# A change to a kernel

A Trainium2 kernel in raw Bass for eight cores. Each change is traced through the code before it is run; then its result is given, and at the end why.

## The inputs

From the reference program:

~~~python
kernel_name = 'mk_sandwich_d1_jaxref_1024_ee0b01'
def setup_inputs(seed: int = 0):
    np.random.seed(seed)
    _w = jnp.asarray
    def _L0_attn_setup():
        import jax, jax.numpy as jnp
        import numpy as np
        DIM = 1024
        def _circ_conv(x, key):
            D = x.shape[-1]
            return jnp.fft.irfft(jnp.fft.rfft(x, axis=-1) * jnp.fft.rfft(key), n=D, axis=-1)
        def _circ_corr(x, key):
            D = x.shape[-1]
            return jnp.fft.irfft(jnp.fft.rfft(x, axis=-1) * jnp.conj(jnp.fft.rfft(key)), n=D, axis=-1)
        key = jax.random.key(seed)
        k0, k1, k2 = jax.random.split(key, 3)
        B, T, D = (4, 2048, DIM)
        x = jax.random.normal(k0, (B, T, D), dtype=jnp.float32)
        bind_key = jax.random.normal(k1, (D,), dtype=jnp.float32) * 0.02
        unbind_key = jax.random.normal(k2, (D,), dtype=jnp.float32) * 0.02
        gate = jnp.ones((1,), dtype=jnp.float32)
        decay = jnp.asarray(0.9, dtype=jnp.float32)
        return {'x': x, 'bind_key': bind_key, 'unbind_key': unbind_key, 'gate': gate, 'decay': decay}
    _L0_attn_in = _L0_attn_setup()
    def _L0_ffn_setup():
        import jax, jax.numpy as jnp
        import numpy as np
        DIM = 1024
        HIDDEN = 3072
        SCALE = 1.0 / 127.0
        def _dequant(w_int, dtype):
            return w_int.astype(dtype) * jnp.asarray(SCALE, dtype)
        key = jax.random.key(seed)
        k_x, k_g, k_u, k_d = jax.random.split(key, 4)
        x = jax.random.normal(k_x, (4, 2048, DIM), dtype=jnp.float32)
        w_gate = jax.random.randint(k_g, (HIDDEN, DIM), -127, 128, dtype=jnp.int32)
        w_up = jax.random.randint(k_u, (HIDDEN, DIM), -127, 128, dtype=jnp.int32)
        w_down = jax.random.randint(k_d, (DIM, HIDDEN), -127, 128, dtype=jnp.int32)
        return {'x': x, 'w_gate': w_gate, 'w_up': w_up, 'w_down': w_down}
    _L0_ffn_in = _L0_ffn_setup()
    _d = {
        "L0_attn_x": _L0_attn_in["x"],
        "L0_attn_bind_key": _L0_attn_in["bind_key"],
        "L0_attn_unbind_key": _L0_attn_in["unbind_key"],
        "L0_attn_gate": _L0_attn_in["gate"],
        "L0_attn_decay": _L0_attn_in["decay"],
        "L0_ffn_w_gate": _L0_ffn_in["w_gate"],
        "L0_ffn_w_up": _L0_ffn_in["w_up"],
        "L0_ffn_w_down": _L0_ffn_in["w_down"],
    }
    _x0 = _d["L0_attn_x"]
    _d["L0_attn_x"] = jax.random.normal(jax.random.fold_in(jax.random.key(seed), 1), (8, 2048, 1024), dtype=_x0.dtype)
    del _x0
    return _d
~~~

## The kernel

This version passes the check below. Lines that stand in the diff are not repeated here, as marked.

~~~python
import numpy as np
from contextlib import ExitStack
import concourse.bass as bass
import concourse.mybir as mybir
from concourse.bass_utils import run_bass_kernel_spmd
F32 = mybir.dt.float32
F16 = mybir.dt.float16
BF16 = mybir.dt.bfloat16
I32 = mybir.dt.int32
AF = mybir.ActivationFunctionType
ALU = mybir.AluOpType
TN = 16
ND = 8
NH = 24
NSLOT = 3
EPS = 1e-5
INV_D = 1.0 / 1024.0
INV127 = 1.0 / 127.0
class Prog:
    def __init__(self, nc, es):
        self.nc, self.es = nc, es
        self.q = {k: [] for k in ("tensor", "vector", "scalar", "gpsimd", "sync")}
        self.sem, self.val, self.seen = {}, {}, {}
        for k in ("tensor", "vector", "scalar", "gpsimd"):
            self.new_sem(k)
    def new_sem(self, name):
        self.sem[name] = self.es.enter_context(self.nc.semaphore("s_" + name))
        self.val[name] = 0
    def wait(self, eng, *toks):
        for tok in toks:
            if tok is None:
                continue
            if isinstance(tok, list):
                self.wait(eng, *tok)
                continue
            name, v = tok
            if self.seen.get((eng, name), 0) >= v:
                continue
            self.seen[(eng, name)] = v
            self.q[eng].append(lambda e, s=self.sem[name], v=v: e.wait_ge(s, v))
    def put(self, eng, fn, *toks, sig=True):
        self.wait(eng, *toks)
        if not sig:
            self.q[eng].append(fn)
            return None
        self.val[eng] += 1
        self.q[eng].append(lambda e, f=fn, s=self.sem[eng]: f(e).then_inc(s, 1))
        return (eng, self.val[eng])
    def dma(self, eng, out, in_, name, *toks):
        if name not in self.sem:
            self.new_sem(name)
        self.wait(eng, *toks)
        self.val[name] += 16
        self.q[eng].append(lambda e, o=out, i=in_, s=self.sem[name]: e.dma_start(out=o, in_=i).then_inc(s, 16))
        return (name, self.val[name])
# ... lines 56 to 64 stand in the diff
    wdt = nc.dram_tensor("wdt", [128, NH * 1024], I32, kind="ExternalInput")
    out = nc.dram_tensor("out", [TN, 128, 1024], F32, kind="ExternalOutput")
    es = ExitStack()
    P = Prog(nc, es)
    top = [16512]
    def at(name, cols, dt, nbytes, off=None):
        if off is None:
            off = top[0]
            top[0] += (nbytes + 31) // 32 * 32
        return nc.alloc_sbuf_tensor_at(name, [128, cols], dt, offset=off), off
    X = [at(f"x{t}", 1024, F32, 4096)[0] for t in range(TN)]
    X2T, _ = at("x2t", 8192, BF16, 16384)
    H, HOFF = [], []
    for e in range(NH):
        h, o = at(f"h{e}", 1024, BF16, 2048)
        H.append(h)
        HOFF.append(o)
    WD, _ = at("wd", NH * 1024, BF16, NH * 2048)
    WGU, WOFF = [], []
    for i in range(NSLOT):
        wt, o = at(f"wgu{i}", 2048, BF16, 4096)
        WGU.append(wt)
        WOFF.append(o)
    V = [at(f"v{i}", 1024, F32, 4096)[0] for i in range(2)]
    X2S, _ = at("x2s", 1024, BF16, 2048)
    SIL = [at(f"sil{i}", 512, BF16, 1024)[0] for i in range(2)]
    G, _ = at("g", 1408, BF16, 2816)
    PW, _ = at("pw", 512, F32, 2048)
    L, _ = at("l", 512, F16, 1024)
    IDN, _ = at("idn", 128, BF16, 256)
    STA, _ = at("sta", 12 * 8, F32, 48 * 8)
# ... lines 96 to 111 stand in the diff
    X2S1, _ = at("x2s1", 1024, BF16, 2048, HOFF[4])
    ps = lambda n, cols, dt: es.enter_context(nc.psum_tensor(n, [128, cols], dt))
# ... lines 114 to 148 stand in the diff
    sq = [None] * TN
    lna = [None] * TN
    x1 = [None] * TN
    c2 = [None] * TN
    sqx = [None] * TN
    ln2 = [None] * TN
# ... lines 155 to 202 stand in the diff
            off = (512 * fc - 128 * a) % 1024
# ... lines 204 to 210 stand in the diff
            retr[t], ln1[t], x1[t - 2] if t >= 2 else None)
# ... lines 212 to 240 stand in the diff
            lna[t], sq[t])
# ... lines 242 to 254 stand in the diff
        old = (x2t[t - 2] if t >= 2 else None) if t < 8 else (x2t[t - 1] if t > 8 else sqx[15])
        x2[t] = P.put("scalar", lambda e: e.activation(
            x2_buf(t)[:], X[t][:], AF.Identity, bias=NB3[:, t:t + 1], scale=R3[:, t:t + 1]), ln2[t], old)
    def x2t_mm(t):
        for d in range(ND):
            x2t[t] = P.put("tensor", lambda e, d=d: e.transpose(
                PT[:, 128 * d:128 * d + 128], x2_buf(t)[:, 128 * d:128 * d + 128], IDN[:]),
                x2[t], ld_idn, free["pt"], sig=(d == ND - 1))
    def evt_op(t, eng, *toks):
        dst = X2T[:].rearrange("p (d t) -> p d t", d=ND)[:, :, 128 * (t % 8):128 * (t % 8) + 128]
        src = PT[:].rearrange("p (d t) -> p d t", d=ND)
        if eng == "scalar":
            evt[t] = P.put("scalar", lambda e: e.activation(dst, src, AF.Identity, bias=0.0, scale=1.0), x2t[t], *toks)
        else:
            evt[t] = P.put("vector", lambda e: e.tensor_copy(dst, src), x2t[t], *toks)
        free["pt"] = evt[t]
    wload = [None] * NH
# ... lines 272 to 279 stand in the diff
    SR = [(PA, 0, "pa0"), (PA, 1, "pa1"), (PS, 0, "ps")]
    def sbank(i):
# ... lines 282 to 359 stand in the diff
                yield e, c
# ... lines 361 to 416 stand in the diff
    def down(hf, tl):
        t = 8 * hf + tl
        pair, keys = dnp[tl % 3]
        c = tl // 4
        ends = []
        for fc in range(2):
            for e in range(NH):
                tok = P.put("tensor", lambda e_, fc=fc, e=e: e_.matmul(
                    pair[:, 512 * fc:512 * fc + 512], H[e][:, 128 * tl:128 * tl + 128],
                    WD[:, 1024 * e + 512 * fc:1024 * e + 512 * fc + 512], start=(e == 0), stop=(e == NH - 1)),
                    ht[(hf, e, c)], wd_tok[e // 4], [free[k] for k in keys], sig=(e == NH - 1))
            ends.append(tok)
            if hf == 0 and fc == 0:
                x2t_mm(8 + tl)
                evt_op(8 + tl, "scalar", dn_start)
        dn_end[(hf, tl)] = ends[1]
        P.put("vector", lambda e: e.bn_stats(STA[:, 12 * (t % 8):12 * (t % 8) + 6], pair[:, 0:512]), ends[0], sig=False)
# ... lines 434 to 462 stand in the diff
        down(1, tl)
    P.wait("sync", store)
    with nc.Block() as block:
        @block.sync
        def _(e):
            for f in P.q["sync"]:
                f(e)
        @block.gpsimd
        def _(e):
            for f in P.q["gpsimd"]:
                f(e)
        @block.vector
        def _(e):
            for f in P.q["vector"]:
                f(e)
        @block.scalar
        def _(e):
            for f in P.q["scalar"]:
                f(e)
        @block.tensor
        def _(e):
            for f in P.q["tensor"]:
                f(e)
    es.close()
    return nc
def kernel(L0_attn_x, L0_attn_bind_key, L0_attn_unbind_key, L0_attn_gate, L0_attn_decay,
           L0_ffn_w_gate, L0_ffn_w_up, L0_ffn_w_down):
    x = np.ascontiguousarray(np.asarray(L0_attn_x), dtype=np.float32)
    b = np.asarray(L0_attn_bind_key)
    u = np.asarray(L0_attn_unbind_key)
    gate = np.asarray(L0_attn_gate).reshape(1)
    decay = np.asarray(L0_attn_decay).reshape(())
    wg = np.asarray(L0_ffn_w_gate)
# ... lines 496 to 506 stand in the diff
    wgt = wg.reshape(NH, 128, ND, 128).transpose(0, 3, 2, 1).reshape(NH, 128, 1024)
    wut = wu.reshape(NH, 128, ND, 128).transpose(0, 3, 2, 1).reshape(NH, 128, 1024)
    wgu_h = np.ascontiguousarray(np.concatenate([wgt, wut], axis=2))
    wdt = np.ascontiguousarray(wd.T.reshape(NH, 128, 1024).transpose(1, 0, 2).reshape(128, NH * 1024))
    nc = build_nc()
# ... lines 512 to 518 stand in the diff
    return np.stack([res.results[c]["out"].reshape(2048, 1024) for c in range(8)], axis=0)
~~~

## The check

Each version is built for the chip and then run in the instruction-level simulator with its race detector on. The run must end, and the outputs must be finite and agree with the reference within bounds. A version can fail by a data race, a semaphore race, a deadlock, NaN or inf, wrong values, a read of memory that it has not written, or a refusal by the build. The simulator fills memory that was never written with NaN and refuses most reads of bytes that still belong to an earlier tile.

## Change 1, to the kernel above

~~~diff
--- before.py
+++ after.py
@@ -56,9 +56,9 @@
 def build_nc():
     nc = bass.Bass("TRN2", target_bir_lowering=False)
     xin = nc.dram_tensor("xin", [TN, 128, 1024], F32, kind="ExternalInput")
-    hbi = nc.dram_tensor("hbi", [128, 1920], F32, kind="ExternalInput")
-    hui = nc.dram_tensor("hui", [128, 1024], F32, kind="ExternalInput")
-    csti = nc.dram_tensor("csti", [128, 1536], F16, kind="ExternalInput")
+    hki = nc.dram_tensor("hki", [128, 789], F32, kind="ExternalInput")
+    csti = nc.dram_tensor("csti", [128, 640], F16, kind="ExternalInput")
+    cspi = nc.dram_tensor("cspi", [128, 512], F16, kind="ExternalInput")
     idni = nc.dram_tensor("idni", [128, 128], BF16, kind="ExternalInput")
     scai = nc.dram_tensor("scai", [128, 2], F32, kind="ExternalInput")
     wgu = nc.dram_tensor("wgu", [NH, 128, 2048], I32, kind="ExternalInput")
@@ -96,16 +96,17 @@
     MV, _ = at("mv", 2 * TN, F32, 8 * TN)
     col = lambda n, w=TN: at(n, w, F32, 4 * w)[0]
     SCA, SIG, LND, S8 = col("sca", 2), col("sig", 1), col("lnd", 1), col("s8", 8)
-    NHF, Z = col("nhf", 1), col("z", 1)
-    R1, NMX, NB1 = col("r1"), col("nmx"), col("nb1")
-    SV, SQV, R2, C2 = col("sv"), col("sqv"), col("r2"), col("c2")
+    Z = col("z", 1)
+    R1, NB1, NB1S, NMXS = col("r1"), col("nb1"), col("nb1s"), col("nmxs")
+    SV, SQV, R2, NC2 = col("sv"), col("sqv"), col("r2"), col("nc2")
     SX, SQX, R3, NB3 = col("sx"), col("sqx"), col("r3"), col("nb3")
-    TA, TB, TC = col("ta"), col("tb"), col("tc")
+    MA, TA, MB, TB, GF = col("ma"), col("ta"), col("mb"), col("tb"), col("gf")
     assert top[0] <= 229368, top[0]
     LF, _ = at("lf", 512, F32, 2048, HOFF[0])
-    CST, _ = at("cst", 1536, F16, 3072, HOFF[1])
-    HB, _ = at("hb", 1920, BF16, 3840, WOFF[1])
-    HU, _ = at("hu", 1024, BF16, 2048, WOFF[2])
+    CST, _ = at("cst", 640, F16, 1280, HOFF[1])
+    CSP, _ = at("csp", 512, F16, 1024, HOFF[2])
+    HK, _ = at("hk", 789, BF16, 1578, HOFF[3])
+    WARM, _ = at("warm", 512, BF16, 1024, HOFF[5])
     XH = [[at(f"xh{c}_{i}", 1024, F16, 2048, HOFF[b + i])[0] for i in range(4)] for c, b in enumerate((20, 12, 20, 20))]
     ZT = [at(f"zt{c}", 4096, BF16, 8192, HOFF[b])[0] for c, b in enumerate((16, 8, 16, 16))]
     JNK = [at(f"jnk{i}", 1024, BF16, 2048, HOFF[6 + i])[0] for i in range(2)]
@@ -114,35 +115,43 @@
     PA, PB, PC = ps("pa", 1024, F32), ps("pb", 1024, F32), ps("pc", 1024, F32)
     PS = ps("psc", 512, F32)
     PT = ps("pt", 1024, BF16)
+    ld_hk = P.dma("gpsimd", HK[:], hki[:, :], "hk")
+    ld_sca = P.dma("scalar", SCA[:], scai[:, :], "sca")
     ld_cst = P.dma("scalar", CST[:], csti[:, :], "cst")
-    ld_sca = P.dma("scalar", SCA[:], scai[:, :], "sca")
     ld_idn = P.dma("scalar", IDN[:], idni[:, :], "idn")
-    ld_hu = P.dma("gpsimd", HU[:], hui[:, :], "hu")
-    ld_hb = P.dma("gpsimd", HB[:], hbi[:, :], "hb")
-    ld_x = [P.dma("sync", X[t][:], xin[t, :, :], f"x{t}") for t in range(TN)]
-    ms_nh = P.put("gpsimd", lambda e: e.memset(NHF[:], -0.5))
+    ld_csp = P.dma("scalar", CSP[:], cspi[:, :], "csp")
+    ld_x = []
+    for t in range(TN):
+        ld_x.append(P.dma("sync", X[t][:], xin[t, :, :], f"x{t}", ld_x[t - 3] if t >= 3 else None))
+    ms_w = P.put("vector", lambda e: e.memset(WARM[:], 0.0))
     ms_z = P.put("vector", lambda e: e.memset(Z[:], 0.0))
+    free = {n: None for n in ("pa0", "pa1", "pb0", "pb1", "pc", "ps", "pt")}
+    def warm(n):
+        for i in range(n):
+            free["pb0"] = P.put("tensor", lambda e: e.matmul(
+                PB[:, 0:512], WARM[:, 0:128], WARM[:], start=True, stop=True), ms_w, sig=(i == n - 1))
     t = P.put("scalar", lambda e: e.activation(SIG[:], SCA[:, 0:1], AF.Sigmoid, bias=Z[:], scale=1.0), ld_sca, ms_z)
     t = P.put("vector", lambda e: e.tensor_scalar(SIG[:], SIG[:], 1e-18, None, ALU.max), t)
     t = P.put("scalar", lambda e: e.activation(LND[:], SIG[:], AF.Ln, bias=Z[:], scale=1.0), t)
-    t = P.put("scalar", lambda e: e.activation(LF[:], CST[:, 0:512], AF.Exp, bias=Z[:], scale=LND[:]), t, ld_cst)
-    tk_pw = P.put("scalar", lambda e: e.activation(PW[:], CST[:, 512:1024], AF.Exp, bias=Z[:], scale=LND[:]))
-    tk_l = P.put("vector", lambda e: e.tensor_tensor(L[:], LF[:], CST[:, 1024:1536], ALU.mult), t)
-    t = None
+    tk_lf = P.put("scalar", lambda e: e.activation(LF[:], CST[:, 0:512], AF.Exp, bias=Z[:], scale=LND[:]), t, ld_cst)
+    warm(10)
     for fc in range(2):
         for a in range(ND):
-            t = P.put("tensor", lambda e, fc=fc, a=a: e.matmul(
-                PC[:, 512 * fc:512 * fc + 512], HU[:, 128 * a:128 * a + 128],
-                HB[:, 128 * a + 512 * fc:128 * a + 512 * fc + 512], start=(a == 0), stop=(a == ND - 1)),
-                ld_hu, ld_hb, sig=(a == ND - 1))
-    pe_g = t
+            pe_g = P.put("tensor", lambda e, fc=fc, a=a: e.matmul(
+                PC[:, 512 * fc:512 * fc + 512], HK[:, 135 * fc + a:135 * fc + a + 128],
+                HK[:, 270 + a:270 + a + 512], start=(a == 0), stop=(a == ND - 1)),
+                ld_hk, sig=(a == ND - 1))
+    warm(10)
     P.put("scalar", lambda e: e.activation(G[:, 0:1024], PC[:], AF.Identity, bias=0.0, scale=SCA[:, 1:2]), pe_g)
     tk_g = P.put("scalar", lambda e: e.activation(G[:, 1024:1408], PC[:, 0:384], AF.Identity, bias=0.0, scale=SCA[:, 1:2]))
+    free["pc"] = tk_g
     st = [None] * TN
     ln1 = [None] * TN
+    ln1s = [None] * TN
     xh = [None] * TN
     scan = [[None] * ND for _ in range(4)]
     zt = [[None] * ND for _ in range(4)]
+    zt0 = None
     s8 = [None] * 4
     retr = [None] * TN
     vv = [None] * TN
@@ -155,48 +164,71 @@
     x2 = [None] * TN
     x2t = [None] * TN
     evt = [None] * TN
-    free = {n: None for n in ("pa0", "pa1", "pb0", "pb1", "pc", "ps", "pt")}
-    free["pc"] = tk_g
     def ln_stats(t):
         P.put("vector", lambda e: e.bn_stats(STA[:, 12 * (t % 8):12 * (t % 8) + 6], X[t][:, 0:512]), ld_x[t], sig=False)
         a = P.put("vector", lambda e: e.bn_stats(STA[:, 12 * (t % 8) + 6:12 * (t % 8) + 12], X[t][:, 512:1024]))
         st[t] = P.put("vector", lambda e: e.bn_aggr(MV[:, 2 * t:2 * t + 2], STA[:, 12 * (t % 8):12 * (t % 8) + 12]), a)
-    def power(dst, src, *toks):
-        return P.put("gpsimd", lambda e: e.tensor_tensor(dst, src, NHF[:], ALU.pow), *toks)
     def ts(dst, src, s1, s2, op0, op1, *toks):
         return P.put("gpsimd", lambda e: e.tensor_scalar(dst, src, s1, s2, op0, op1), *toks)
     def ln1_small(t):
         c = slice(t, t + 1)
-        a = ts(TA[:, c], MV[:, 2 * t + 1:2 * t + 2], EPS, 1.0, ALU.add, ALU.mult, st[t])
-        b = ts(NMX[:, c], MV[:, 2 * t:2 * t + 1], -1.0, 1.0, ALU.mult, ALU.mult)
-        a = power(R1[:, c], TA[:, c], a, ms_nh)
-        ln1[t] = ts(NB1[:, c], NMX[:, c], R1[:, c], 1.0, ALU.mult, ALU.mult, a, b)
-    def xhat(t):
+        a = ts(R1[:, c], MV[:, 2 * t + 1:2 * t + 2], EPS, -0.5, ALU.add, ALU.pow, st[t])
+        ln1[t] = ts(NB1[:, c], MV[:, 2 * t:2 * t + 1], R1[:, c], -1.0, ALU.mult, ALU.mult, a)
+    def ln1_shift(t):
+        c = slice(t, t + 1)
+        ts(NMXS[:, c], MV[:, 2 * t:2 * t + 1], -1.0 / 32, 1.0, ALU.mult, ALU.mult)
+        ln1s[t] = ts(NB1S[:, c], NB1[:, c], 1.0 / 32, 1.0, ALU.mult, ALU.mult, ln1[t])
+    def xhat(t, eng="gpsimd"):
         ch, i = t // 4, t % 4
         old = scan[0][ND - 1] if ch == 2 else (scan[2][ND - 1] if ch == 3 else None)
-        xh[t] = P.put("gpsimd", lambda e: e.tensor_scalar(
-            XH[ch][i][:], X[t][:], R1[:, t:t + 1], NB1[:, t:t + 1], ALU.mult, ALU.add), ln1[t], old)
+        if eng == "scalar":
+            xh[t] = P.put("scalar", lambda e: e.activation(
+                XH[ch][i][:], X[t][:], AF.Identity, bias=NB1[:, t:t + 1], scale=R1[:, t:t + 1]), ln1[t], old)
+        else:
+            xh[t] = P.put("gpsimd", lambda e: e.tensor_scalar(
+                XH[ch][i][:], X[t][:], R1[:, t:t + 1], NB1[:, t:t + 1], ALU.mult, ALU.add), ln1[t], old)
     def scan_mm(ch, d, bank, key):
         for sg in range(4):
             scan[ch][d] = P.put("tensor", lambda e, sg=sg: e.matmul(
                 bank[:, 128 * sg:512], XH[ch][sg][:, 128 * d:128 * d + 128], L[:, 0:512 - 128 * sg],
                 start=(sg == 0), stop=(sg == 3), skip_group_check=True),
                 tk_l, xh[4 * ch + sg], free[key], sig=(sg == 3))
-    def scan_ev(ch, d, bank, key, eng="vector"):
+    def scan_ev(ch, d, bank, key):
         dst = ZT[ch][:, 512 * d:512 * d + 512]
         old = retr[3] if ch == 2 else (retr[11] if ch == 3 else None)
-        if ch == 0 and eng == "scalar":
-            zt[ch][d] = P.put("scalar", lambda e: e.activation(dst, bank[:], AF.Identity, bias=0.0, scale=1.0), scan[ch][d])
-        elif ch == 0:
-            zt[ch][d] = P.put("vector", lambda e: e.tensor_copy(dst, bank[:]), scan[ch][d])
-        else:
-            zt[ch][d] = P.put("vector", lambda e: e.scalar_tensor_tensor(
-                dst, PW[:], S8[:, d:d + 1], bank[:], ALU.mult, ALU.add), scan[ch][d], tk_pw, s8[ch - 1], old)
+        zt[ch][d] = P.put("vector", lambda e: e.scalar_tensor_tensor(
+            dst, PW[:], S8[:, d:d + 1], bank[:], ALU.mult, ALU.add), scan[ch][d], tk_pw, s8[ch - 1], old)
         free[key] = zt[ch][d]
         if d == ND - 1 and ch < 3:
-            s8[ch] = P.put("vector", lambda e: e.tensor_copy(
-                S8[:].rearrange("p (d o) -> p d o", o=1),
-                ZT[ch][:].rearrange("p (d t) -> p d t", d=ND)[:, :, 511:512]), zt[ch])
+            s8_op(ch, zt[ch])
+    def s8_op(ch, toks):
+        s8[ch] = P.put("vector", lambda e: e.tensor_copy(
+            S8[:].rearrange("p (d o) -> p d o", o=1),
+            ZT[ch][:].rearrange("p (d t) -> p d t", d=ND)[:, :, 511:512]), toks)
+    def scan_first():
+        for d in range(ND):
+            tok = P.put("tensor", lambda e, d=d: e.matmul(
+                PA[:, 128 * d:128 * d + 128], XH[0][0][:, 128 * d:128 * d + 128], L[:, 0:128],
+                start=True, stop=True), tk_l, xh[0], sig=(d == ND - 1))
+        z = P.put("scalar", lambda e: e.activation(
+            ZT[0][:].rearrange("p (d t) -> p d t", d=ND)[:, :, 0:128], PA[:].rearrange("p (d t) -> p d t", d=ND),
+            AF.Identity, bias=0.0, scale=1.0), tok)
+        free["pa0"] = free["pa1"] = z
+        return z
+    def scan_next(d, bank, key, eng):
+        for sg in range(4):
+            lo, off = (0, 128) if sg == 0 else (128 * sg - 128, 0)
+            tok = P.put("tensor", lambda e, sg=sg, lo=lo, off=off: e.matmul(
+                bank[:, lo:384], XH[0][sg][:, 128 * d:128 * d + 128], L[:, off:off + 384 - lo],
+                start=(sg == 0), stop=(sg == 3), skip_group_check=True),
+                tk_l, xh[sg], free[key], sig=(sg == 3))
+        scan[0][d] = tok
+        dst = ZT[0][:, 512 * d + 128:512 * d + 512]
+        if eng == "scalar":
+            zt[0][d] = P.put("scalar", lambda e: e.activation(dst, bank[:, 0:384], AF.Identity, bias=0.0, scale=1.0), tok)
+        else:
+            zt[0][d] = P.put("vector", lambda e: e.tensor_copy(dst, bank[:, 0:384]), tok)
+        free[key] = zt[0][d]
     def retr_mm(t, fc, pair, keys):
         ch, i = t // 4, t % 4
         for a in range(ND):
@@ -204,7 +236,7 @@
             retr[t] = P.put("tensor", lambda e, a=a, off=off: e.matmul(
                 pair[:, 512 * fc:512 * fc + 512], ZT[ch][:, 512 * a + 128 * i:512 * a + 128 * i + 128],
                 G[:, off:off + 512], start=(a == 0), stop=(a == ND - 1)),
-                zt[ch][a], tk_g, [free[k] for k in keys], sig=(a == ND - 1))
+                zt0 if t == 0 else zt[ch][a], tk_g, [free[k] for k in keys], sig=(a == ND - 1))
     def v_op(t, pair, keys):
         vv[t] = P.put("vector", lambda e: e.scalar_tensor_tensor(
             V[t % 2][:], X[t][:], R1[:, t:t + 1], pair[:], ALU.mult, ALU.add, accum_out=SV[:, t:t + 1]),
@@ -212,29 +244,21 @@
         for k in keys:
             free[k] = vv[t]
     jtok = [None, None, None]
+    jseq = []
     def junk(t):
         i = len(jseq) % 2 if t < 8 else 2
         jseq.append(i)
         return i, (JNK[i] if i < 2 else X2S)
-    jseq = []
     def sq_op(t):
         i, jnk = junk(t)
         jtok[i] = sq[t] = P.put("scalar", lambda e: e.activation(
-            jnk[:], V[t % 2][:], AF.Square, bias=NB1[:, t:t + 1], scale=1.0, accum_out=SQV[:, t:t + 1]),
-            vv[t], x2t[6] if t >= 8 else None, jtok[i])
-    def rstd_small(t, s, s2, shift, rdst, *toks):
+            jnk[:], V[t % 2][:], AF.Square, bias=NB1S[:, t:t + 1], scale=1.0 / 32, accum_out=SQV[:, t:t + 1]),
+            vv[t], ln1s[t], x2t[6] if t >= 8 else None, jtok[i])
+    def lna_small(t):
         c = slice(t, t + 1)
-        a = ts(TA[:, c], s[:, c], INV_D, shift[:, c], ALU.mult, ALU.add, *toks)
-        b = ts(TB[:, c], TA[:, c], TA[:, c], -1.0, ALU.mult, ALU.mult, a)
-        b = ts(TC[:, c], s2[:, c], INV_D, TB[:, c], ALU.mult, ALU.add, b)
-        b = ts(TC[:, c], TC[:, c], EPS, 1.0, ALU.add, ALU.mult, b)
-        return power(rdst[:, c], TC[:, c], b), a
-    def lna_small(t):
-        lna[t], _ = rstd_small(t, SV, SQV, NB1, R2, sq[t], vv[t])
-    def c2_small(t):
-        c = slice(t, t + 1)
-        a = ts(TB[:, c], SV[:, c], -INV_D, 1.0, ALU.mult, ALU.mult, lna[t])
-        c2[t] = ts(C2[:, c], TB[:, c], R2[:, c], 1.0, ALU.mult, ALU.mult, a)
+        a = ts(MA[:, c], SV[:, c], INV_D, NB1[:, c], ALU.mult, ALU.add, vv[t])
+        a = ts(TA[:, c], MA[:, c], MA[:, c], EPS, ALU.mult, ALU.subtract, a)
+        lna[t] = ts(R2[:, c], SQV[:, c], TA[:, c], -0.5, ALU.subtract, ALU.pow, a, sq[t])
     def x1_op(t):
         x1[t] = P.put("vector", lambda e: e.scalar_tensor_tensor(
             X[t][:], V[t % 2][:], R2[:, t:t + 1], X[t][:], ALU.mult, ALU.add, accum_out=SX[:, t:t + 1]),
@@ -242,13 +266,14 @@
     def sqx_op(t):
         i, jnk = junk(t)
         jtok[i] = sqx[t] = P.put("scalar", lambda e: e.activation(
-            jnk[:], X[t][:], AF.Square, bias=NMX[:, t:t + 1], scale=1.0, accum_out=SQX[:, t:t + 1]), x1[t], jtok[i])
+            jnk[:], X[t][:], AF.Square, bias=NMXS[:, t:t + 1], scale=1.0 / 32, accum_out=SQX[:, t:t + 1]), x1[t], jtok[i])
     def ln2_small(t):
         c = slice(t, t + 1)
-        r, _ = rstd_small(t, SX, SQX, NMX, R3, sqx[t], c2[t])
-        r = ts(R3[:, c], R3[:, c], INV127, 1.0, ALU.mult, ALU.mult, r)
-        a = ts(TB[:, c], SX[:, c], -INV_D, 1.0, ALU.mult, ALU.mult)
-        ln2[t] = ts(NB3[:, c], TB[:, c], R3[:, c], 1.0, ALU.mult, ALU.mult, r, a)
+        c2[t] = ts(NC2[:, c], SV[:, c], INV_D, R2[:, c], ALU.mult, ALU.mult, lna[t])
+        a = ts(MB[:, c], SX[:, c], INV_D, MV[:, 2 * t:2 * t + 1], ALU.mult, ALU.subtract, x1[t])
+        a = ts(TB[:, c], MB[:, c], MB[:, c], EPS, ALU.mult, ALU.subtract, a)
+        a = ts(R3[:, c], SQX[:, c], TB[:, c], -0.5, ALU.subtract, ALU.pow, a, sqx[t])
+        ln2[t] = ts(NB3[:, c], SX[:, c], -INV_D, R3[:, c], ALU.mult, ALU.mult, a)
     def x2_buf(t):
         return X2S1 if (t < 8 and t % 2 == 1) else X2S
     def x2_op(t):
@@ -272,8 +297,7 @@
     upend = {}
     def load_w(hf, e):
         i = (hf * NH + e) % NSLOT
-        old = upend.get(hf * NH + e - NSLOT, pe_g)
-        wload[e] = P.dma("gpsimd", WGU[i][:], wgu[e, :, :], f"wg{i}", old)
+        wload[e] = P.dma("gpsimd", WGU[i][:], wgu[e, :, :], f"wg{i}", upend.get(hf * NH + e - NSLOT))
     wd_tok = []
     def load_wd(i):
         wd_tok.append(P.dma("gpsimd", WD[:, 4096 * i:4096 * i + 4096], wdt[:, 4096 * i:4096 * i + 4096], f"wd{i}"))
@@ -282,78 +306,99 @@
         ten, h, key = SR[i % 3]
         return ten[:, 512 * h:512 * h + 512], key
     RP = [(PC, ["pc"]), (PB, ["pb0", "pb1"])]
+    ln_stats(0)
+    ln1_small(0)
+    xhat(0)
+    ln_stats(1)
+    tk_l = P.put("vector", lambda e: e.tensor_tensor(L[:, 0:128], LF[:, 0:128], CST[:, 512:640], ALU.mult), tk_lf)
+    tk_l = P.put("vector", lambda e: e.tensor_copy(L[:, 128:512], LF[:, 128:512]))
+    ln1_small(1)
+    xhat(1, "scalar")
+    scan_first_done = scan_first()
+    zt0 = scan_first_done
+    ln_stats(2)
+    ln1_small(2)
+    xhat(2)
+    ln_stats(3)
+    ln1_small(3)
+    xhat(3, "scalar")
+    tk_pw = P.put("scalar", lambda e: e.activation(PW[:], CSP[:], AF.Exp, bias=Z[:], scale=LND[:]), ld_csp)
+    for fc in range(2):
+        retr_mm(0, fc, *RP[0])
     for t in range(4):
+        ln1_shift(t)
+    ln_stats(4)
+    ln1_small(4)
+    xhat(4)
+    ln_stats(5)
+    ln1_small(5)
+    xhat(5)
+    v_op(0, *RP[0])
+    for d in range(ND):
+        b, key = sbank(d)
+        scan_next(d, b, key, "vector" if d % 2 else "scalar")
+        if d == 2:
+            sq_op(0)
+            lna_small(0)
+    s8_op(0, zt[0])
+    x1_op(0)
+    ln1_shift(4)
+    ln1_shift(5)
+    sqx_op(0)
+    ln2_small(0)
+    for t in (6, 7):
         ln_stats(t)
         ln1_small(t)
         xhat(t)
-    for d in range(ND):
-        b, k = sbank(d)
-        scan_mm(0, d, b, k)
-        scan_ev(0, d, b, k, "scalar" if d % 2 == 0 else "vector")
-    for t in (4, 5):
-        ln_stats(t)
-        ln1_small(t)
-        xhat(t)
-    def step(k):
-        if 1 <= k:
-            sqx_op(k - 1)
-            ln2_small(k - 1)
+        ln1_shift(t)
+    for k in range(1, 8):
+        for fc in range(2):
+            retr_mm(k, fc, *RP[k % 2])
+        if k >= 2:
+            x2t_mm(k - 2)
         v_op(k, *RP[k % 2])
         sq_op(k)
         lna_small(k)
-        if k >= 1:
-            x2_op(k - 1)
-    for k in range(8):
-        for fc in range(2):
-            retr_mm(k, fc, *RP[k % 2])
-        step(k)
+        x2_op(k - 1)
         if k >= 2:
-            x2t_mm(k - 2)
-            evt_op(k - 2, "scalar")
-        if k < 2:
-            ln_stats(6 + k)
-            ln1_small(6 + k)
-            xhat(6 + k)
-        x1_op(k)
-        c2_small(k)
-        if k == 2:
-            for d in range(ND):
-                b, key = sbank(ND + d)
+            evt_op(k - 2, "vector")
+        if k in (2, 3):
+            for d in range(4 * k - 8, 4 * k - 4):
+                b, key = sbank(d)
                 scan_mm(1, d, b, key)
                 scan_ev(1, d, b, key)
+        x1_op(k)
+        sqx_op(k)
+        ln2_small(k)
         if k == 3:
             for e in range(NSLOT):
                 load_w(0, e)
         if k >= 4:
             ln_stats(4 + k)
             ln1_small(4 + k)
+            ln1_shift(4 + k)
             xhat(4 + k)
     silt = [None, None]
     ht = {}
-    def slot(hf, n, e, c):
+    dn_end = {}
+    def products(hf, n, e, c, half):
         s = (hf * NH + e) % NSLOT
         ten, k0, k1 = ((PA, "pa0", "pa1"), (PB, "pb0", "pb1"))[(n + hf) % 2]
         ev = [evt[8 * hf + 4 * c + i] for i in range(4)]
-        for half, key in ((0, k0), (1, k1)):
-            for d in range(ND):
-                tok = P.put("tensor", lambda e_, d=d, half=half: e_.matmul(
-                    ten[:, 512 * half:512 * half + 512], WGU[s][:, 1024 * half + 128 * d:1024 * half + 128 * d + 128],
-                    X2T[:, 1024 * d + 512 * c:1024 * d + 512 * c + 512], start=(d == 0), stop=(d == ND - 1)),
-                    wload[e], ev, free[key], sig=(d == ND - 1))
-            if half == 0:
-                tg = tok
-        tu = tok
-        upend[hf * NH + e] = tu
-        sil = SIL[n % 2]
-        tsil = P.put("scalar", lambda e_: e_.activation(sil[:], ten[:, 0:512], AF.Silu, bias=Z[:], scale=1.0), tg, silt[n % 2])
-        free[k0] = tsil
-        th = P.put("vector", lambda e_: e_.scalar_tensor_tensor(
-            H[e][:, 512 * c:512 * c + 512], sil[:], INV127, ten[:, 512:1024], ALU.mult, ALU.mult),
-            tsil, tu, dn_end.get((hf - 1, 4 * c + 3)))
-        silt[n % 2] = th
-        free[k1] = th
-        ht[(hf, e, c)] = th
-    dn_end = {}
+        for d in range(ND):
+            tok = P.put("tensor", lambda e_, d=d: e_.matmul(
+                ten[:, 512 * half:512 * half + 512], WGU[s][:, 1024 * half + 128 * d:1024 * half + 128 * d + 128],
+                X2T[:, 1024 * d + 512 * c:1024 * d + 512 * c + 512], start=(d == 0), stop=(d == ND - 1)),
+                wload[e], ev, free[(k0, k1)[half]], sig=(d == ND - 1))
+        if half == 0:
+            silt[n % 2] = P.put("scalar", lambda e_: e_.activation(
+                SIL[n % 2][:], ten[:, 0:512], AF.Silu, bias=Z[:], scale=INV127), tok, silt[n % 2])
+            free[k0] = silt[n % 2]
+        else:
+            upend[hf * NH + e] = tok
+            ht[(hf, e, c)] = silt[n % 2] = free[k1] = P.put("vector", lambda e_: e_.scalar_tensor_tensor(
+                H[e][:, 512 * c:512 * c + 512], SIL[n % 2][:], INV127 * INV127, ten[:, 512:1024], ALU.mult, ALU.mult),
+                silt[n % 2], tok, dn_end.get((hf - 1, 4 * c + 3)))
     def order():
         for c in range(2):
             for e in range(NSLOT):
@@ -361,56 +406,47 @@
         for e in range(NSLOT, NH):
             for c in range(2):
                 yield e, c
-    items = {}
-    n = 3
+    work = {}
+    def put_at(n, half, fn):
+        work.setdefault((n, half), []).append(fn)
+    SB = [(PC[:, 0:512], "pc"), (PC[:, 512:1024], "pc1"), (PS[:], "ps")]
+    free["pc1"] = free["pc"]
+    def scan_item(ch, d):
+        b, key = SB[d % 3]
+        scan_mm(ch, d, b, key)
+        scan_ev(ch, d, b, key)
+    def retr_item(t, fc):
+        retr_mm(t, fc, PC, ["pc", "pc1"])
+        if fc == 1:
+            v_op(t, PC, ["pc", "pc1"])
+            sq_op(t)
+            lna_small(t)
+    put_at(0, 1, lambda: (x2t_mm(6), evt_op(6, "vector")))
+    put_at(2, 0, lambda: (x2t_mm(7), evt_op(7, "vector")))
+    n = 4
     for ch in (2, 3):
-        for d in range(0, ND, 2):
-            items[n] = [("s", ch, d), ("s", ch, d + 1)]
-            n += 1
+        for d in range(ND):
+            put_at(n + d // 2, d % 2, lambda ch=ch, d=d: scan_item(ch, d))
+        n += 4
         for t in range(4 * ch, 4 * ch + 4):
-            items[n] = [("r", t, 0)]
-            items[n + 1] = [("r", t, 1)]
+            put_at(n, 1, lambda t=t: retr_item(t, 0))
+            put_at(n + 1, 1, lambda t=t: retr_item(t, 1))
+            put_at(n + 2, 1, lambda t=t: x1_op(t))
+            put_at(n + 3, 0, lambda t=t: (sqx_op(t), ln2_small(t)))
             n += 2
-    later = {}
-    def at_slot(m, fn):
-        later.setdefault(m, []).append(fn)
     for t in range(12, 16):
-        m = 4 + 2 * (t - 12)
-        at_slot(m, lambda t=t: ln_stats(t))
-        at_slot(m, lambda t=t: ln1_small(t))
-        at_slot(max(m, 9), lambda t=t: xhat(t))
-    sqx_op(7)
-    ln2_small(7)
+        put_at(9 + 2 * (t - 12), 0, lambda t=t: (ln_stats(t), ln1_small(t), ln1_shift(t), xhat(t)))
     x2_op(7)
     for n, (e, c) in enumerate(order()):
-        slot(0, n, e, c)
-        if c == 1 and e + NSLOT < NH:
-            load_w(0, e + NSLOT)
-        if e in (3, 6, 9, 12, 15, 18) and c == 1:
-            load_wd(len(wd_tok))
-        for fn in later.pop(n, []):
-            fn()
-        if n == 0:
-            x2t_mm(6)
-            evt_op(6, "scalar")
-        if n == 2:
-            x2t_mm(7)
-            evt_op(7, "scalar")
-        for it in items.get(n, []):
-            if it[0] == "s":
-                _, ch, d = it
-                scan_mm(ch, d, PS[:], "ps")
-                scan_ev(ch, d, PS[:], "ps")
-            else:
-                _, t, fc = it
-                retr_mm(t, fc, PC, ["pc"])
-                if fc == 1:
-                    v_op(t, PC, ["pc"])
-                    sq_op(t)
-                    lna_small(t)
-                    at_slot(n + 1, lambda t=t: (x1_op(t), c2_small(t)))
-                    at_slot(n + 2, lambda t=t: (sqx_op(t), ln2_small(t)))
-    dnp = [(PC, ["pc"]), (PA, ["pa0", "pa1"]), (PB, ["pb0", "pb1"])]
+        for half in range(2):
+            products(0, n, e, c, half)
+            if half == 1 and c == 1 and e + NSLOT < NH:
+                load_w(0, e + NSLOT)
+            if half == 1 and e in (3, 6, 9, 12, 15, 18) and c == 1:
+                load_wd(len(wd_tok))
+            for fn in work.pop((n, half), []):
+                fn()
+    dnp = [(PC, ["pc", "pc1"]), (PA, ["pa0", "pa1"]), (PB, ["pb0", "pb1"])]
     fin = [None] * TN
     obuf = [None, None]
     store = []
@@ -434,29 +470,29 @@
         a = P.put("vector", lambda e: e.bn_stats(STA[:, 12 * (t % 8) + 6:12 * (t % 8) + 12], pair[:, 512:1024]), ends[1])
         a = P.put("vector", lambda e: e.bn_aggr(MV[:, 2 * t:2 * t + 2], STA[:, 12 * (t % 8):12 * (t % 8) + 12]), a)
         s = slice(t, t + 1)
-        b = ts(TA[:, s], MV[:, 2 * t + 1:2 * t + 2], EPS, 1.0, ALU.add, ALU.mult, a)
-        b = power(R1[:, s], TA[:, s], b)
-        g = ts(TB[:, s], MV[:, 2 * t:2 * t + 1], R1[:, s], -1.0, ALU.mult, ALU.mult, b)
-        g = ts(NB1[:, s], TB[:, s], C2[:, s], 1.0, ALU.add, ALU.mult, g, c2[t])
+        b = ts(R1[:, s], MV[:, 2 * t + 1:2 * t + 2], EPS, -0.5, ALU.add, ALU.pow, a)
+        g = ts(GF[:, s], MV[:, 2 * t:2 * t + 1], R1[:, s], NC2[:, s], ALU.mult, ALU.add, b, c2[t])
         o = V[tl % 2]
-        y = P.put("scalar", lambda e: e.activation(o[:], pair[:], AF.Identity, bias=NB1[:, s], scale=R1[:, s]), g, obuf[tl % 2])
+        for lo, hi in (((0, 512), (512, 1024)) if t == TN - 1 else ((0, 1024),)):
+            y = P.put("scalar", lambda e, lo=lo, hi=hi: e.activation(
+                o[:, lo:hi], pair[:, lo:hi], AF.Identity, bias=0.0, scale=R1[:, s]), b, obuf[tl % 2])
+            fin[t] = P.put("vector", lambda e, lo=lo, hi=hi: e.scalar_tensor_tensor(
+                X[t][:, lo:hi], o[:, lo:hi], GF[:, s], X[t][:, lo:hi], ALU.subtract, ALU.add), y, g)
+            store.append(P.dma("sync", out[t, :, lo:hi], X[t][:, lo:hi], f"st{t}", fin[t]))
         for k in keys:
             free[k] = y
-        fin[t] = P.put("vector", lambda e: e.tensor_tensor(X[t][:], X[t][:], o[:], ALU.add), y)
         obuf[tl % 2] = fin[t]
-        store.append(P.dma("sync", out[t, :, :], X[t][:], f"st{t}", fin[t]))
     dn_start = upend[NH - 1]
     x2_op(8)
     for tl in range(8):
-        if tl < 7:
-            pass
         down(0, tl)
         if tl < 7:
             x2_op(9 + tl)
         if tl < NSLOT:
             load_w(1, tl)
     for n, (e, c) in enumerate(order()):
-        slot(1, n, e, c)
+        for half in range(2):
+            products(1, n, e, c, half)
         if c == 1 and e + NSLOT < NH:
             load_w(1, e + NSLOT)
     for tl in range(8):
@@ -496,11 +532,13 @@
     wu = np.asarray(L0_ffn_w_up)
     wd = np.asarray(L0_ffn_w_down)
     q = np.arange(128)[:, None]
-    hbi = np.ascontiguousarray(b[(q + np.arange(1920)[None, :]) % 1024])
-    hui = np.ascontiguousarray(u[(q + np.arange(1024)[None, :]) % 1024])
+    n = np.arange(135)[None, :]
+    hki = np.ascontiguousarray(np.concatenate(
+        [u[(8 * q + n) % 1024], u[(8 * q + n + 512) % 1024], b[(8 * q + np.arange(519)[None, :]) % 1024]], axis=1))
     jj = np.arange(512)[None, :]
     csti = np.ascontiguousarray(np.concatenate(
-        [np.maximum(jj - q, 0), np.broadcast_to(jj + 1, (128, 512)), jj >= q], axis=1).astype(np.float16))
+        [np.maximum(jj - q, 0), jj[:, :128] >= q], axis=1).astype(np.float16))
+    cspi = np.ascontiguousarray(np.broadcast_to(jj + 1, (128, 512)).astype(np.float16))
     idni = np.eye(128, dtype=np.float32).astype(mybir.dt.np(BF16))
     scai = np.ascontiguousarray(np.concatenate(
         [np.broadcast_to(decay, (128, 1)), np.broadcast_to(gate, (128, 1))], axis=1).astype(np.float32))
@@ -512,7 +550,7 @@
     in_maps = []
     for c in range(8):
         in_maps.append(dict(
-            xin=x[c].reshape(TN, 128, 1024), hbi=hbi, hui=hui, csti=csti, idni=idni, scai=scai,
+            xin=x[c].reshape(TN, 128, 1024), hki=hki, csti=csti, cspi=cspi, idni=idni, scai=scai,
             wgu=wgu_h, wdt=wdt,
         ))
     res = run_bass_kernel_spmd(nc, in_maps, core_ids=list(range(8)))
~~~

### Trace

1. Hunks in order.
- Inputs: `hbi`/`hui` become `hki` [128,789]; `csti` shrinks to 640 and `cspi` is new.
- Columns: `NHF`, `NMX`, `C2`, `TC` go; `NB1S`, `NMXS`, `NC2`, `MA`, `MB`, `GF` come.
- Aliases: `CST` HOFF[1], `CSP` HOFF[2], `HK` HOFF[3], `WARM` HOFF[5].
- Prologue: chained x loads, warm matmuls in PB bank 0, new G build in PC.
- LN helpers are refolded; `scan_first`/`scan_next` are new; `zt0` gates retrieval 0.
- `load_w` loses `pe_g`. The main loop is reordered, `slot` becomes `products`, and `work` is keyed by (n, half) with a "pc1" key.
- `down`: new final arithmetic, with tile 15 split into two stores on `st15`.
- Host arrays follow.

2. Space, in bytes. 16512 + X 65536 + X2T 16384 + H 49152 + WD 49152 + WGU 12288 + V 8192 = 217216. X2S, SIL, G, PW, L, IDN, STA and MV bring 227968. Five 32-byte columns give 228128, and seventeen of 64 bytes give 229216. The assert allows 229368, so it holds.

3. G build. `HK[:, 135*fc+a : +128]` is u[8q+a+m+512fc], and `HK[:, 270+a : +512]` is b[8q+a+j]. Over q and a, s = 8q+a covers 0..1023 once. The result depends on j-m-512fc, equal mod 1024 to the old j+512fc-m. The largest index is 270+7+512 = 789 and the u parts end at 135 and 270. The F32 to BF16 cast is issued from gpsimd, which the Trainium skill's DMA page requires for a cast. The bf16 operands start at element multiples, which is legal.

4. Who writes `L`? Columns 0:128 come from LF times the CST mask and 128:512 from a copy of LF; there j>q always, so no mask is needed. The last `tk_l` covers both, because its count includes the first increment. `scan_first` reads it after both puts.

5. `scan_next`: sg 0 writes 0:384 from `L[:,128:512]`; sg 1 0:384 from `L[:,0:384]`; sg 2 128:384 from `L[:,0:256]`; sg 3 256:384 from `L[:,0:128]`. The start matmul covers all columns used. `scan_first` puts eight single start/stop groups in two banks, and nothing accumulates onto cleared bits. Scalar reads PA only after the last token, and `free["pa0"]`/`free["pa1"]` hold later scans back. Retrieval 0 needs only tokens 0..127 of ZT, covered by `zt0`; tiles 1..3 wait on `zt[0][a]`. Does `S8` see column 511? `s8_op(0, zt[0])` waits for all eight evacuations.

6. Warm matmuls read WARM after `ms_w`. PB is next written by tile 1's retrieval, on the same engine and behind `free["pb0"]`. Closed.

7. Statistics. SQV is mean((V+NB1)^2) because scale and bias both carry 1/32. TA = MA²-EPS and R2 = (SQV-TA)^-0.5, which is right. MB = SX/D - mean matches NMXS, and R3 follows. R3 has lost 1/127, so the gate psum is 127g, corrected by `scale=INV127`; the up side has `INV127 * INV127`, giving silu·u/127 as before. The output is (o-GF)+X with GF = mean·R1+NC2 and NC2 = -C2, which is equal. Does `sqx_op` lack a wait for NMXS? `sq_op(t)` earlier on scalar waits `ln1s[t]`, whose count comes after the NMXS increment. That suspicion ends at that line.

8. Queue order, first trips. Tensor: warm, G, warm, scan_first, retr 0, scan_next 0..7. Scalar: sigmoid, ln, exp, G copies, xhat 1, z, xhat 3, PW, evacuations, with `sq_op(0)` after d=2. Vector: stats 0 and 1, L, stats 2 to 5, `v_op(0)`, odd evacuations. `v_op(0)` needs retr 0, which precedes the scans, so no cycle. Middle trip k=4: retr(4), x2t(2) with x2[2] issued at k=3, v, sq, lna, x2(3), evt(2), x1, sqx, ln2. Each wait names an earlier issue.

9. Work slots. Chunk 2 scans run at n=4..7 and retrievals 8..15 (x1 of tile 11 at 16, sqx at 17). Chunk 3 scans run at 16..19, retrievals 20..27, and sqx(15) at 29. xhat 12..15 run at 9, 11, 13, 15 after scan[2][7] at n=7. H[16] is written at n=32, H[8] at 16, H[4] at 8 and H[6] at 12, all after the last use of their aliases. Evt 7 is issued at (2,0), before c=1 at n=3. All keys are below 48, so all are popped.

10. Banks. `free["pc1"] = free["pc"]` takes vv[6], the last PC reader. Scans rotate pc, pc1, ps; retrieval and `down` wait on both keys. `products` evaluates `silt[n % 2]` as an argument before assigning it, and `free[k0]`/`free[k1]` guard the halves. WGU no longer overlays G operands, so a first load with no wait is sound. `load_w(0,3)` at n=3 uses upend[0], set by half 1.

11. Final tile. For t=15 the loop runs twice. Trip 0 issues `P.dma("sync", out[15,:,0:512], ..., "st15", fin)` with token 16. Trip 1 issues the second half with token 32, and `P.dma` reuses the existing semaphore. Does anything order the second DMA after the first? Its wait is the second `fin[t]`, a vector token depending on y and g, not on the first store. Both can be in flight.

12. Then `P.wait("sync", store)` walks the list: ("st15",16), then ("st15",32). `seen` is below 16, so `wait_ge(st15, 16)` is really emitted, after both DMAs have been issued. The Trainium skill's DMA page says two DMAs in flight sharing one semaphore can fill each other's counts, and that the same queue does not order completions. So 16 can be met by a mixture of increments. The other reused names do not have this shape: wg0 is reloaded only after `upend`, which follows `wload`. The later wait for 32 makes the data complete, so values are unharmed, but the intermediate wait is ambiguous.

13. Weighing. Memory order, arithmetic, space and queue order all close. The one open fault is the wait for 16 on `st15`, met at the very end: an intermediate threshold over two unordered DMA increments. If the detector treats stores of one queue as ordered, the version would pass. The forecast leans to a semaphore race.

Verdict before the run: it fails with a semaphore race (chance of passing: 42 in 100).

### Result

The version was refused by the build.

~~~text
AssertionError: tensor_scalar on nc.gpsimd: op0=add and op1=pow must each be one of bypass, add, subtract, mult, max, min, is_equal, is_gt, is_ge, is_le, is_lt, the Pool engine's TENSOR_SCALAR op set (neuron-cc: NCC_IXCG966 "Instruction engine check failed (Pool)"; a bit-vector op pair is a Vector-engine-only form there, NCC_IBIR766). not_equal and the bit-vector ops run on nc.vector.tensor_scalar; divide, pow, mod and abs_max on neither engine's tensor_scalar
  line 506, in build_nc: @block.gpsimd
  line 509, in _: f(e)
  line 47, in <lambda>: self.q[eng].append(lambda e, f=fn, s=self.sem[eng]: f(e).then_inc(s, 1))
  line 172, in <lambda>: return P.put("gpsimd", lambda e: e.tensor_scalar(dst, src, s1, s2, op0, op1), *toks)
~~~

## Trying a fix

The message refuses a Pool `tensor_scalar` with `op0=add` and `op1=pow`, because `pow` is outside that instruction's op set. Change 1 removed `power`, the Pool `tensor_tensor` against `NHF`, and folded the exponent -0.5 into `ts` in `ln1_small`; the first emitted call stops the build. The same slip stands in `lna_small` and `ln2_small` (`subtract`, `pow`) and in `down` (`add`, `pow`). A repair can supply the power in the form that the passing kernel built. Placed in `ts`, it covers all four calls: the first operation goes to `dst`, then a waited `tensor_tensor` raises it by a restored, initialised `NHF`. Hidden behind the refusal is the fault of step 12: the wait for 16 on `st15` races with the second store's increments, ordered after neither that wait nor the first store. Giving each half its own semaphore removes it.

~~~diff
--- before.py
+++ after.py
@@ -97,5 +97,5 @@
     col = lambda n, w=TN: at(n, w, F32, 4 * w)[0]
     SCA, SIG, LND, S8 = col("sca", 2), col("sig", 1), col("lnd", 1), col("s8", 8)
-    Z = col("z", 1)
+    Z, NHF = col("z", 1), col("nhf", 1)
     R1, NB1, NB1S, NMXS = col("r1"), col("nb1"), col("nb1s"), col("nmxs")
     SV, SQV, R2, NC2 = col("sv"), col("sqv"), col("r2"), col("nc2")
@@ -124,4 +124,5 @@
     for t in range(TN):
         ld_x.append(P.dma("sync", X[t][:], xin[t, :, :], f"x{t}", ld_x[t - 3] if t >= 3 else None))
+    ms_nh = P.put("gpsimd", lambda e: e.memset(NHF[:], -0.5))
     ms_w = P.put("vector", lambda e: e.memset(WARM[:], 0.0))
     ms_z = P.put("vector", lambda e: e.memset(Z[:], 0.0))
@@ -170,4 +171,7 @@
         st[t] = P.put("vector", lambda e: e.bn_aggr(MV[:, 2 * t:2 * t + 2], STA[:, 12 * (t % 8):12 * (t % 8) + 12]), a)
     def ts(dst, src, s1, s2, op0, op1, *toks):
+        if op1 == ALU.pow:
+            a = P.put("gpsimd", lambda e: e.tensor_scalar(dst, src, s1, 1.0, op0, ALU.mult), *toks)
+            return P.put("gpsimd", lambda e: e.tensor_tensor(dst, dst, NHF[:], ALU.pow), a, ms_nh)
         return P.put("gpsimd", lambda e: e.tensor_scalar(dst, src, s1, s2, op0, op1), *toks)
     def ln1_small(t):
@@ -479,5 +483,5 @@
             fin[t] = P.put("vector", lambda e, lo=lo, hi=hi: e.scalar_tensor_tensor(
                 X[t][:, lo:hi], o[:, lo:hi], GF[:, s], X[t][:, lo:hi], ALU.subtract, ALU.add), y, g)
-            store.append(P.dma("sync", out[t, :, lo:hi], X[t][:, lo:hi], f"st{t}", fin[t]))
+            store.append(P.dma("sync", out[t, :, lo:hi], X[t][:, lo:hi], f"st{t}_{lo}", fin[t]))
         for k in keys:
             free[k] = y
~~~

All four powers now use the accepted Pool `tensor_tensor` form. Readers wait for the second token, so they see the finished value, and the in-place step waits for the first. `NHF` adds 32 bytes to 229216, giving 229248, below 229368. The two halves of tile 15 no longer share a count, at the price of one more semaphore. The remaining risk is a fault in the large reordering that the refusal hid; the traced aliases and bank hand-overs appear sound. Chance of passing: 79 in 100.

The patched version passed the check.

The run confirms that all four `pow` sites build and that outputs agree; the patched version was not run on a chip. It cures the fault and keeps the change, giving up only the one-instruction form of each power. The two `st15` halves now have separate semaphores. No run tested that hunk alone, so the race it removes rests on the ordering rule, not on a result. No other printed `ts` call uses `pow`.

## Why change 1 failed

The rule comes from the build's message: a Pool `tensor_scalar` takes each op from a fixed set, and the power operation is in neither engine's set. Before the change a separate `tensor_tensor` with the -0.5 column protected these lines, and `ts` carried only `add` and `mult`.

The last hunk of the patch, which names the semaphores `st{t}_{lo}`, rests on another rule and answers a fault that the refusal did not report. Of several DMA increments on one semaphore, none of them waited for yet, one that a wait for at least a count did not count is safe only when ordered after the wait or after the increments counted. The second store was issued before that wait and depended on `fin[t]`, not on the first store.

On a chip. The build refuses this version, so no program exists and nothing reaches a chip.

The trace in hindsight. Step 7 went wrong. It closed `R2 = (SQV-TA)^-0.5` as algebra without asking whether Pool's `tensor_scalar` accepts `ALU.pow`. Step 3 tested the legality of the cast and the operand starts, but no step did so for the new op pairs. Step 13 repeated the error: it called the `st15` wait the one open fault, and the verdict forecast a semaphore race where the build refused the version.

The removed line `e.tensor_tensor(dst, src, NHF[:], ALU.pow)` was the printed clue. The passing kernel kept a column set to -0.5 and a separate instruction for each root, while every printed `ts` call there used only `add` and `mult`. That does not prove the ban, but it marks `pow` in `ts` as a form that the printed passing code never uses.

Steps 11 and 12 read the `st15` code correctly: two stores in flight add 16 each to one semaphore, and the wait for 16 is emitted. By the ordering rule that wait races. The build stopped before the simulator could report it, and the patched version passed with the semaphores already separate, so no run shows the detector's answer. The byte sums in step 2 recount correctly.

To carry over. When a change moves an operation into another instruction, as here a Pool `tensor_tensor` `pow` into the second op of a `tensor_scalar`, check each op against the set that the new instruction allows on that engine, as well as the algebra.
